# A change to a kernel

A Trainium2 kernel in raw Bass. Each change is traced through the code before it is run; then its result is given, and at the end why.

## The inputs

From the reference program:

~~~python
kernel_name = 'mk_prb_d1_jaxref_r8_3a6730'
~~~

The reference program's inputs, by name, type and shape:

~~~text
L0_attn_x: float32 [4, 512, 128]
L0_attn_Wqkv: float32 [128, 384]
L0_attn_Wout: float32 [128, 128]
L0_attn_head_scales: float32 [8]
L0_attn_head_dirs: float32 [8, 3]
L0_ffn_wqkv: float32 [2, 128, 1536]
L0_ffn_q_scale: float32 [2, 64]
L0_ffn_k_scale: float32 [2, 64]
L0_ffn_wo: float32 [2, 512, 128]
L0_ffn_ln_g: float32 [2, 128]
L0_ffn_ln_b: float32 [2, 128]
L0_ffn_w1: float32 [2, 128, 682]
L0_ffn_b1: float32 [2, 682]
L0_ffn_w2: float32 [2, 341, 128]
L0_ffn_b2: float32 [2, 128]
~~~

## The kernel

This version passes the check below. Parts that the changes do not touch are left out, as marked.

~~~python
from contextlib import ExitStack
import numpy as np
import concourse.bass as bass
from concourse import mybir
F32 = mybir.dt.float32
BF16 = mybir.dt.bfloat16
ALU = mybir.AluOpType
ACT = mybir.ActivationFunctionType
AX = mybir.AxisListType
P = 128
B, T, D = 4, 512, 128
NT = T // P
EPS = 1e-5
NEG = -1e30
# ... lines 15 to 19 left out
DEPTH, FH, FD, WIN = 2, 8, 64, 64
INNER = FH * FD
NP = FH // 2
HID = int(D * 4 * 2 / 3)
CH = [(c, min(P, HID - c)) for c in range(0, HID, P)]
QK_SCALE = 8.0
NB = 2
TURNS = B // NB
GROUPS = [(l, bb) for l in range(DEPTH) for bb in range(NB)]
TILES = [(l, bb, t) for l, bb in GROUPS for t in range(NT)]
NTL = len(TILES)
RING = 7
def max_units(g):
    h = GH * g
    return ([([h + i], 3) for i in range(4)] + [([h + i], 2) for i in range(4)]
            + [([h, h + 1], 1), ([h + 2, h + 3], 1), ([h, h + 1, h + 2, h + 3], 0)])
def exp_units(g):
    h = GH * g
# ... lines 38 to 43 left out
def fillers():
    out = []
    for bb in range(NB):
        out += [("mmax", bb, g, k) for g in range(2) for k in range(NU)] + [("mmaxT", bb)]
    for bb in range(NB):
        for g in range(2):
            out += [("mexp", bb, g, k) for k in range(6)] + [("mpv", bb, g, 0)]
            out += [("mexp", bb, g, k) for k in range(6, 10)] + [("mpv", bb, g, 1)]
            out += [("mexp", bb, g, 10), ("mpv", bb, g, 2), ("mpv", bb, g, 3), ("mden", bb, g)]
        out += [("mout", bb)]
    return out
def order():
    out = [("xT", bb) for bb in range(NB)]
# ... lines 57 to 63 stand in the diff
        last = NT * gi + NT - 1
        for at, what in ((last + 2, "wo"), (last + 3, "mean"), (last + 3, "var"), (last + 3, "rstd"),
# ... lines 66 to 107 stand in the diff
    m[IDENT] = k == n
    m[MEAN] = 1.0 / D
    m[DEN] = k == 32 * (n // 32) + MD
    m[CAUS] = np.where(n <= k, 0.0, NEG)
    m[CAUST] = np.where(n >= k, 0.0, NEG)
# ... lines 113 to 124 stand in the diff
    freqs = t[:, None] * (f(1.0) / f(10000.0) ** (half / f(FD)))[None, :]
    base = (half + f(0.4 * FD)) / f(1.4 * FD)
    scale = base[None, :] ** ((t - T // 2) / f(WIN // 2))[:, None]
    cos, sin, scale = (np.concatenate([a, a], 1).astype(f) for a in (np.cos(freqs), np.sin(freqs), scale))
    sin[:, :FD // 2] *= -1
    rope = np.stack([cos * scale * f(QK_SCALE), sin * scale * f(QK_SCALE), cos / scale, sin / scale]).astype(f)
    return m, rope
def build(nc, x, Wqkv, Wout, head_scales, head_dirs, wqkv, q_scale, k_scale, wo, ln_g, ln_b, w1, b1, w2, b2,
          consts, rope, out):
    steps = order()
    unit, nth, count = {}, {}, {}
    for st in steps:
        for i in range(UNITS[st[0]]):
            unit[st + (i,)] = len(unit)
            nth[st + (i,)] = count.get(st[0], 0)
            count[st[0]] = nth[st + (i,)] + 1
    by_number = list(unit)
    with ExitStack() as ctx:
        def sb(name, shape, dt=F32):
            return ctx.enter_context(nc.sbuf_tensor(name, shape, dt))
        def sem(name):
            return ctx.enter_context(nc.semaphore(name))
        ps = ctx.enter_context(nc.psum_tensor("ps", [P, RING, 512], F32))
        spill = nc.dram_tensor("spill", (NB, 2, P, 3, T), BF16, kind="Internal").ap()
        acc = ctx.enter_context(nc.psum_tensor("acc", [P, 512], F32))
        cf = sb("cf", [P, CAUS, P])
        cb = sb("cb", [P, N_CONST, P], BF16)
        identf, identb = cf[:, IDENT, :], cb[:, IDENT, :]
        Wm = sb("Wm", [P, 3 * D])
# ... lines 154 to 172 left out
        xT = sb("xT", [P, NB, T])
        hT = sb("hT", [P, NB, T])
# ... lines 175 to 186 left out
        ss = sb("ss", [P, 2, 2 * FH])
        ssc = sb("ssc", [P, 2, 2 * FH])
        rn = sb("rn", [P, 2, 2 * FH])
        qkn = sb("qkn", [P, 2, 2 * FH, FD])
        qk = sb("qk", [P, 2 * FH, FD])
# ... lines 192 to 206 stand in the diff
        vl = sb("vl", [P, NT])
# ... lines 208 to 214 stand in the diff
        rest = gl
        staged = pm[:, :, :].rearrange("p k n -> p (k n)")[:, 0:(N_CONST - CAUS) * P]\
            .rearrange("p (c n) -> p c n", n=P)
        rp = oT[:, :, :].rearrange("p c n -> p (c n)")[:, 0:4 * NT * FD]\
# ... lines 219 to 223 left out
        s_pset = sem("pool_prologue")
        go_pool, go_act, go_dve, go_pe = (sem(f"counts_at_zero_{e}") for e in ("pool", "act", "dve", "pe"))
        s_over = sem("turn_over")
        done = {k: sem("pe_" + k) for k in count}
# ... lines 228 to 256 left out
        s_ssc = sem("win_sumsq_clamped")
        s_rn = sem("win_rnorm")
        s_qkn = sem("win_qk_normed")
        s_rc = sem("rope_cos")
        s_rs = sem("rope_sin")
        s_qk = sem("rope_sum")
        s_va = sem("win_v")
        s_ve = [sem(f"win_v_even_in{t}") for t in range(NT)]
# ... lines 265 to 275 stand in the diff
        s_vl = sem("ln_var")
        s_rl = sem("ln_rstd")
# ... lines 278 to 286 left out
        def turn_ends(eng, go):
            eng.drain().then_inc(s_over, 1)
            eng.wait_ge(go, 1)
            eng.sem_clear(go)
        def bank(st, i):
            return ps[:, unit[st + (i,)] % RING, :]
        def last_read(u):
            kind, a, i = u[0], u[1], u[-1]
            if kind == "xT":
                return s_xT, a + 1
            if kind == "mqkv":
                return (s_re, 2 * a + i + 1) if i < 2 else (s_mv, a + 1)
            if kind == "qkv":
# ... lines 300 to 314 stand in the diff
            if kind == "mean":
                return s_hc, a + 1
            if kind == "var":
                return s_vl, a + 1
            if kind == "rstd":
                return s_hu, a + 1
            if kind == "mlp":
                if i == 2 * NCH:
                    l, bb = GROUPS[a]
                    return (s_xT, NB * (l + 1) + bb + 1) if l + 1 < DEPTH else (s_y1, bb + 1)
                return (s_uu, NCH * a + i // 2 + 1) if i % 2 else (s_gl, NCH * a + i // 2 + 1)
            if kind == "mmax":
                return s_mmx, nth[u] + 1
            if kind == "mmaxT":
                return s_mmT, a + 1
            if kind == "mexp":
                return s_pm, nth[u] + 1
            if kind == "mden":
                return s_mrec, nth[u] + 1
            if kind == "mout":
                return s_aT, a + 1
            assert kind == "yT"
            return s_yo, a + 1
        def emptied(st, i):
            n = unit[st + (i,)]
            return last_read(by_number[n - RING]) if n >= RING else (done[st[0]], 0)
        def filled(st, i):
            return done[st[0]], nth[st + (i,)] + 1
        def tile_of(n):
            l, bb, t = TILES[n]
            return l, bb, t, n // NT
# ... lines 346 to 356 left out
        for l in range(DEPTH):
# ... lines 358 to 364 left out
            for i, a in ((0, ln_g), (1, ln_b), (2, b2)):
                loads.append((col[:, l, i:i + 1], a[l, :].rearrange("(p a) -> p a", a=1)))
        for h in range(MH):
# ... lines 368 to 381 stand in the diff
                        .then_inc(s_x[bb], 16)
                for st in steps:
                    kind = st[0]
                    if kind == "mqkv":
                        bb = st[1]
                        for w in range(2):
                            sp.wait_ge(s_p2, 2 * bb + w + 1)
                            sp.dma_start(spill[bb, w], part[:, bb, w, :, :]).then_inc(s_spill[bb], 16)
                        sp.wait_ge(s_spill[bb], 32)
# ... lines 391 to 396 left out
                    elif kind == "mmaxT":
                        bb = st[1]
                        sp.wait_ge(s_mmT, bb + 1)
                        for p in range(3):
                            for i in range(NT):
                                r = NT * MH * p + MH * i
                                sp.dma_start(stq[KS + p:KS + p + 1, bb, :, P * i:P * i + P],
                                                 mmT[r:r + MH, bb, :]).then_inc(s_mst[bb], 16)
                    elif kind == "qkv":
# ... lines 406 to 415 stand in the diff
                        sp.wait_ge(s_yo, bb + 1)
                        sp.dma_start(out[turn * NB + bb].rearrange("(t p) d -> p t d", p=P),
                                         yo[:, bb, :, :]).then_inc(s_out[bb], 16)
                for bb in range(NB):
                    sp.wait_ge(s_out[bb], 16)
                sp.wait_ge(s_over, 4)
                sp.sem_clear(of_a_turn)
                for go in (go_pool, go_act, go_dve, go_pe):
                    sp.drain().then_inc(go, 1)
        @block.gpsimd
        def _(pool):
            pool.memset(WoE[:, :, :], 0.0).then_inc(s_wclr, 1)
# ... lines 428 to 442 stand in the diff
                    for j in range(2):
                        for hf in range(2):
                            a = 32 * (hf if j == 0 else 1 - hf)
                            pool.tensor_tensor(
                                rt[:, l, 2 * w + j, :, 32 * hf:32 * hf + 32],
                                rp[:, 2 * w + j, :, 32 * hf:32 * hf + 32],
                                qs[:, l, w:w + 1, a:a + 32].to_broadcast([P, NT, 32]), ALU.mult)\
                                    .then_inc(s_pset, 1)
            pool.wait_ge(s_pset, N_PSET)
            with pool.Fori(0, TURNS) as turn:
                for st in steps:
                    kind = st[0]
                    if kind == "xT" and st[1] == 0:
                        for bb in range(NB):
# ... lines 457 to 468 stand in the diff
                            hs = slice(FH * w, FH * w + FH)
# ... lines 470 to 478 stand in the diff
                    elif kind == "rstd":
                        gi = st[1]
                        pool.wait_ge(s_vl, gi + 1)
                        pool.wait_ge(done["rstd"], gi)
                        pool.tensor_tensor(rl[:, :], vl[:, :], mhalf[:, 0:NT], ALU.pow).then_inc(s_rl, 1)
                    elif kind == "mean":
# ... lines 485 to 488 left out
                        pool.tensor_tensor(hq[:, :], hc[:, :], hc[:, :], ALU.mult).then_inc(s_hq, 1)
                    elif kind == "mden":
# ... lines 491 to 493 left out
                        pool.tensor_tensor(oraw[:, g, :], oraw[:, g, :], mrec[:, :], ALU.mult).then_inc(s_on, 1)
                turn_ends(pool, go_pool)
# ... lines 496 to 502 stand in the diff
            with act.Fori(0, TURNS) as turn:
                for st in steps:
                    kind = st[0]
                    if kind == "hT":
# ... lines 507 to 511 left out
                    elif kind == "h2":
# ... lines 513 to 515 left out
                        act.wait_ge(done["qkv"], 3 * NT * (gi + 1))
                        shift(bb, s_hs)
                    elif kind == "mqkv":
                        bb = st[1]
                        for w in range(2):
                            act.wait_ge(*filled(st, w))
                            src = bank(st, w)
                            act.activation(part[:, bb, w, 0, :], src, ACT.Copy).then_inc(s_p0, 1)
                        act.wait_ge(*filled(st, 2))
                        src = bank(st, 2)
                        act.activation(mv[:, bb, :, :, 0:MD],
                                           src.rearrange("p (t h d) -> p t h d", t=NT, h=MH), ACT.Copy)\
                                               .then_inc(s_mv, 1)
                    elif kind == "ropeT":
                        n = st[1]
# ... lines 531 to 542 stand in the diff
                        n = st[1]
                        l, bb, t, gi = tile_of(n)
                        for w in range(2):
                            act.wait_ge(*filled(st, w))
                            src = bank(st, w)
                            act.wait_ge(s_ss, n)
                            act.activation(sq[:, FH * w:FH * w + FH, :],
                                               src.rearrange("p (h d) -> p h d", h=FH), ACT.Square)\
# ... lines 551 to 585 stand in the diff
                        for c, (c0, r) in enumerate(CH):
                            act.wait_ge(*filled(st, 2 * c))
# ... lines 588 to 592 left out
                    elif kind == "mexp":
                        _, bb, g, k = st
                        hs, J = exp_units(g)[k]
                        wd = len(hs) * (T - P * J)
                        act.wait_ge(*filled(st, 0))
                        src = bank(st, 0)
                        act.wait_ge(s_mpv, NT * (2 * bb + g) + (k >= NPM))
                        act.activation(pm[:, k % NPM, 0:wd], src[:, 0:wd], ACT.Exp).then_inc(s_pm, 1)
                    elif kind == "mmaxT":
                        bb = st[1]
                        act.wait_ge(*filled(st, 0))
                        src = bank(st, 0)[:, 0:P // 2].bitcast(BF16)
                        act.activation(mmT[:, bb, :], src, ACT.Copy).then_inc(s_mmT, 1)
                    elif kind == "mout":
                        bb = st[1]
                        act.wait_ge(*filled(st, 0))
                        src = bank(st, 0)
                        act.activation(aT[:, bb, :], src, ACT.Copy).then_inc(s_aT, 1)
                turn_ends(act, go_act)
        @block.vector
        def _(dve):
            dve.wait_ge(s_load, 16 * N_LOADS)
            dve.tensor_copy(cb[:, 0:CAUS, :], cf[:, :, :]).then_inc(s_dset, 1)
            dve.tensor_copy(cb[:, CAUS:N_CONST, :], staged).then_inc(s_dset, 1)
            wk = Wm[:, D:2 * D].rearrange("p (h d) -> p h d", h=MH)
            wk2 = Wk2[:, :].rearrange("p (h d) -> p h d", h=MH)
            dve.tensor_tensor(wdot[:, :, :], wk[:, :, 0:3], dirs[:, :, :], ALU.mult).then_inc(s_dset, 1)
# ... lines 620 to 631 left out
            def split(src, p0, rest_, p1, p2, s, n):
                dve.tensor_copy(p0, src).then_inc(s, 1)
                dve.wait_ge(s, n + 1)
                dve.tensor_tensor(rest_, src, p0, ALU.subtract).then_inc(s, 1)
                dve.wait_ge(s, n + 2)
                dve.tensor_copy(p1, rest_).then_inc(s, 1)
                dve.wait_ge(s, n + 3)
                dve.tensor_tensor(p2, rest_, p1, ALU.subtract).then_inc(s, 1)
            with dve.Fori(0, TURNS) as turn:
                for st in steps:
                    kind = st[0]
                    if kind == "xT":
# ... lines 644 to 661 left out
                        dve.wait_ge(*filled(st, 0))
                        src = bank(st, 0)
                        dve.tensor_copy(xT[:, bb, :], src).then_inc(s_xT, 1)
                    elif kind == "mqkv":
                        bb = st[1]
                        for w in range(2):
                            i = 2 * bb + w
                            dve.wait_ge(*filled(st, w))
# ... lines 670 to 674 left out
                            dve.wait_ge(s_re, i + 1)
                            dve.tensor_copy(part[:, bb, w, 1, :], rest[:, w, :]).then_inc(s_p1, 1)
# ... lines 677 to 737 stand in the diff
                        dve.wait_ge(*filled(st, 0))
                        src = bank(st, 0)
                        dve.wait_ge(s_hT, 2 * (NB * l + bb) + 2)
                        dve.wait_ge(done["mqkv"], 3 * NB)
                        dve.tensor_tensor(xT[:, bb, :], src, xT[:, bb, :], ALU.add).then_inc(s_x1, 1)
                    elif kind == "mean":
                        gi = st[1]
                        bb = GROUPS[gi][1]
                        dve.wait_ge(*filled(st, 0))
                        src = bank(st, 0)
                        dve.wait_ge(done["mlp"], (2 * NCH + 1) * gi)
                        dve.tensor_tensor(hc[:, :], hT[:, bb, :], src, ALU.subtract).then_inc(s_hc, 1)
                    elif kind == "var":
                        gi = st[1]
                        dve.wait_ge(*filled(st, 0))
# ... lines 753 to 755 left out
                    elif kind == "rstd":
                        gi = st[1]
                        l, bb = GROUPS[gi]
                        dve.wait_ge(*filled(st, 0))
                        src = bank(st, 0)
                        dve.wait_ge(s_hq, gi + 1)
                        dve.tensor_tensor(hc[:, :], hc[:, :], src, ALU.mult).then_inc(s_hu, 1)
                        dve.wait_ge(s_hu, gi + 1)
                        dve.tensor_scalar(hc[:, :], hc[:, :], col[:, l, 0:1], col[:, l, 1:2],
                                          ALU.mult, ALU.add).then_inc(s_hn, 1)
                    elif kind == "mlp":
                        gi = st[1]
                        l, bb = GROUPS[gi]
                        for c, (c0, r) in enumerate(CH):
                            dve.wait_ge(*filled(st, 2 * c + 1))
# ... lines 771 to 781 left out
                    elif kind == "mmax":
                        _, bb, g, k = st
                        hs, I = max_units(g)[k]
# ... lines 785 to 787 left out
                        dve.tensor_reduce(mmx[:, bb, I, hs[0]:hs[-1] + 1], src, AX.X, ALU.max,
                                              negate=True).then_inc(s_mmx, 1)
# ... lines 790 to 817 left out
        def _(pe):
# ... lines 819 to 821 left out
            def mm(o, a, b, start=True, stop=True):
                return pe.matmul(o, a, b, start=start, stop=stop)
            with pe.Fori(0, TURNS) as turn:
                for st in steps:
                    kind = st[0]
                    if kind == "xT":
                        bb = st[1]
                        pe.wait_ge(*emptied(st, 0))
# ... lines 830 to 834 left out
                    elif kind == "mqkv":
                        bb = st[1]
                        pe.wait_ge(s_xT, bb + 1)
                        pe.wait_ge(*emptied(st, 0))
                        mm(bank(st, 0), Wm[:, 0:D], xT[:, bb, :]).then_inc(done[kind], 1)
                        pe.wait_ge(*emptied(st, 1))
                        mm(bank(st, 1), Wk2[:, :], xT[:, bb, :]).then_inc(done[kind], 1)
                        pe.wait_ge(*emptied(st, 2))
# ... lines 843 to 846 left out
                    elif kind == "qkv":
# ... lines 848 to 850 left out
                        for w in range(3):
                            pe.wait_ge(*emptied(st, w))
# ... lines 853 to 855 left out
                    elif kind == "ropeT":
                        n = st[1]
                        pe.wait_ge(s_qk, n + 1)
                        for w in range(2):
                            pe.wait_ge(*emptied(st, w))
                            o = bank(st, w)
                            for c in range(NP):
                                h = FH * w + 2 * c
# ... lines 864 to 870 stand in the diff
                        pe.wait_ge(s_kT, n + 1)
# ... lines 872 to 938 stand in the diff
                        l, bb = GROUPS[gi]
                        pe.wait_ge(*emptied(st, 0))
                        o = bank(st, 0)
                        pe.wait_ge(s_oT, NT * (gi + 1))
# ... lines 943 to 945 left out
                    elif kind == "mean":
                        gi = st[1]
                        bb = GROUPS[gi][1]
                        pe.wait_ge(*emptied(st, 0))
                        o = bank(st, 0)
                        pe.wait_ge(s_hs, 2 * gi + 2)
                        mm(o, cf[:, MEAN, :], hT[:, bb, :]).then_inc(done[kind], 1)
                    elif kind == "var":
                        gi = st[1]
                        pe.wait_ge(*emptied(st, 0))
# ... lines 956 to 960 left out
                    elif kind == "rstd":
                        gi = st[1]
                        pe.wait_ge(*emptied(st, 0))
# ... lines 964 to 968 left out
                    elif kind == "mlp":
# ... lines 970 to 972 left out
                        for c, (c0, r) in enumerate(CH):
                            for i, first in ((0, HID + c0), (1, c0)):
                                pe.wait_ge(*emptied(st, 2 * c + i))
# ... lines 976 to 983 left out
                    elif kind == "mmax":
                        _, bb, g, k = st
                        hs, I = max_units(g)[k]
# ... lines 987 to 1002 left out
                    elif kind == "mexp":
                        _, bb, g, k = st
                        hs, J = exp_units(g)[k]
# ... lines 1006 to 1055 left out
def kernel(**inputs):
# ... lines 1057 to 1063 left out
    for name, a in given:
        arrays[f"in_{name}_dram"] = a
        args.append(nc.dram_tensor(f"in_{name}_dram", a.shape, _mybir.dt.from_np(a.dtype),
                                   kind="ExternalInput").ap())
    args.append(nc.dram_tensor("out_0_dram", (B, T, D), _mybir.dt.float32, kind="ExternalOutput").ap())
# ... lines 1069 to 1071 left out
~~~

## The check

Each version is built for the chip and then run in the instruction-level simulator with its race detector on. The run must end, and the outputs must be finite and agree with the reference within bounds. A version can fail by a data race, a semaphore race, a deadlock, NaN or inf, wrong values, a read of memory that it has not written, or a refusal by the build. The simulator fills memory that was never written with NaN and refuses most reads of bytes that still belong to an earlier tile. The race detector takes semaphore waits and drains, with what follows from them, as order. Queue order serves between TensorE's matmuls and transposes, except in the row-tile case below; on another engine it does not order a compute instruction's write after an earlier compute instruction's read, whatever the distance. It also counts as data races, when nothing orders them, two engines on one PSUM bank and 32-partition quadrant, reads included; two matmuls from different row tiles of one tiling mode into one bank and quadrant; and two Pool instructions in which different Q7 cores both read or both write the same 16 partitions, the cores being counted from each operand's start partition. A wait on an engine's compute instruction covers its earlier compute instructions. Most reads of SBUF or PSUM bytes last written under another tensor's name are refused, padding included.

## Change 1, to the kernel above

~~~diff
--- before.py
+++ after.py
@@ -57,7 +57,7 @@
     out += [("hT", 0, bb) for bb in range(NB)]
     out += [("mqkv", bb) for bb in range(NB)]
     fill = fillers()
-    slots = NTL + 3
+    slots = NTL + 2
     per = -(-len(fill) // (2 * (slots - FIRST_FILL + 1)))
     tail = {}
     for gi in range(len(GROUPS)):
@@ -66,42 +66,47 @@
                          (last + 4, "mlp")):
             tail.setdefault(min(at, slots), []).append((what, gi))
     for s in range(slots + 1):
+        late = tail.get(s, [])
+        if s < NTL:
+            out.append(("qkv", s))
         if 0 <= s - 1 < NTL:
             out.append(("ropeT", s - 1))
         if s < NTL:
-            out.append(("qkv", s))
+            out.append(("sums", s))
         if 0 <= s - 2 < NTL:
             out.append(("pv", s - 2))
-        late = tail.get(s, [])
         out += [x for x in late if x[0] == "mean"]
-        if 0 <= s - 1 < NTL:
-            out.append(("smax", s - 1))
-        if 0 <= s - 2 < NTL:
-            out.append(("oT", s - 2))
         if s >= FIRST_FILL:
             out += fill[:per]
             fill = fill[per:]
+        if 0 <= s - 1 < NTL:
+            out += [("score", s - 1), ("exp", s - 1)]
+        if s < NTL:
+            out.append(("norm", s))
         out += [x for x in late if x[0] in ("wo", "var")]
-        if 0 <= s - 1 < NTL:
-            out.append(("smaxT", s - 1))
         if s >= FIRST_FILL:
             out += fill[:per]
             fill = fill[per:]
+        if 0 <= s - 1 < NTL:
+            out.append(("weights", s - 1))
         out += [("h2", gi) for what, gi in late if what == "wo"]
+        if s < NTL:
+            out.append(("rope", s))
         out += [x for x in late if x[0] == "rstd"]
+        if 0 <= s - 1 < NTL:
+            out.append(("wT", s - 1))
         out += [x for x in late if x[0] == "mlp"]
-        if 0 <= s - 1 < NTL:
-            out.append(("sexp", s - 1))
         out += [("hT", GROUPS[gi][0] + 1, GROUPS[gi][1]) for what, gi in late
                 if what == "mlp" and GROUPS[gi][0] + 1 < DEPTH]
     assert not fill
     out += [("yT", bb) for bb in range(NB)]
     return out
-UNITS = {"xT": 1, "mqkv": 3, "qkv": 3, "ropeT": 2, "smax": 2, "smaxT": 1, "sexp": 2, "pv": 2, "oT": 1,
+UNITS = {"xT": 1, "mqkv": 3, "qkv": 3, "ropeT": 2, "score": 2, "wT": 2, "pv": 1,
          "wo": 1, "mean": 1, "var": 1, "rstd": 1, "mlp": 2 * len(CH) + 1, "yT": 1, "mmax": 1, "mmaxT": 1,
-         "mexp": 1, "mpv": 0, "hT": 0, "h2": 0, "mden": 1, "mout": 1}
-IDENT, MEAN, DEN, CAUS, CAUST, WIN1, WINT, WINTE, WIN0, WINT0, COMBO = range(11)
-N_CONST = COMBO + 2 * NP
+         "mexp": 1, "mpv": 0, "hT": 0, "h2": 0, "sums": 0, "norm": 0, "rope": 0, "exp": 0, "weights": 0,
+         "mden": 1, "mout": 1}
+IDENT, MEAN, DEN, CAUS, CAUST, WIN1, WINE, WIN0 = range(8)
+N_CONST = WIN0 + 1
 def constants():
     m = np.zeros((N_CONST, P, P), np.float32)
     k, n = np.arange(P)[:, None], np.arange(P)[None, :]
@@ -113,12 +118,8 @@
     i = k % WIN
     win = np.where(np.where(n < WIN, n >= i, n - WIN <= i), 0.0, NEG)
     m[WIN1] = win
-    m[WINT] = win.T
-    m[WINTE] = np.roll(win.T, WIN, axis=0)
-    m[WIN0] = np.where(n < WIN, NEG, win)
-    m[WINT0] = np.where(k >= WIN, NEG, m[WINTE])
-    for c in range(2 * NP):
-        m[COMBO + c] = (k < 6 * NP) & (k % (2 * NP) == c)
+    m[WINE] = np.roll(win, WIN, axis=1)
+    m[WIN0] = np.where(n < WIN, m[WINE], NEG)
     f = np.float32
     half = np.arange(0, FD, 2).astype(f)
     t = np.arange(T).astype(f)
@@ -192,15 +193,13 @@
         rs = sb("rs", [P, 2 * FH, FD])
         bdq = sb("bdq", [P, 2, NP, 2, 2, WIN])
         kT = sb("kT", [P, NP, WIN + T])
-        va = sb("va", [P, NT, FH, FD + 1])
-        ve = sb("ve", [P, NT, FH, FD + 1])
+        va = sb("va", [P, NT, FH, FD])
+        ve = sb("ve", [P, NT, FH, FD])
         wmx = sb("wmx", [P, 2, 2 * NP])
-        wmr = sb("wmr", [P, 2, 2 * NP])
-        wm3 = sb("wm3", [P, 2, P], BF16)
-        wmT = sb("wmT", [P, 2, P], BF16)
-        pw = sb("pw", [P, 2, NP, 2, WIN])
-        wrec = sb("wrec", [P, 2, FH])
-        otok = sb("otok", [P, 2, FH, FD])
+        pw = sb("pw", [P, 2, NP, P])
+        wsum = sb("wsum", [P, 2, 2 * NP])
+        wrec = sb("wrec", [P, 2, 2 * NP])
+        pT = sb("pT", [P, 2, NP, 2, WIN])
         oT = sb("oT", [P, NP, T])
         hc = sb("hc", [P, T])
         hq = sb("hq", [P, T])
@@ -208,7 +207,7 @@
         rl = sb("rl", [P, NT])
         mhalf = sb("mhalf", [P, 2 * FH])
         gl = sb("gl", [P, len(CH), T])
-        xn = otok[:, :, :, :].rearrange("p b h d -> p (b h d)").rearrange("p (b t d) -> p b t d", b=NB, t=NT)
+        xn = pT[:, :, :, :, :].rearrange("p w c a i -> p (w c a i)").rearrange("p (b t d) -> p b t d", b=NB, t=NT)
         yo = xn
         part = pm[:, :, :].rearrange("p k n -> p (k n)")[:, 0:NB * 3 * T].bitcast(BF16)\
             .rearrange("p (b w r n) -> p b w r n", b=NB, w=2, r=3)
@@ -265,11 +264,10 @@
         s_bdq = sem("win_qT")
         s_kT = sem("win_kT")
         s_wmx = sem("win_max")
-        s_wm = sem("win_max_parts")
-        s_wmT = sem("win_max_rows")
         s_pw = sem("win_exp")
         s_wrec = sem("win_recip")
-        s_ot = sem("win_o")
+        s_wn = sem("win_weights")
+        s_pT = sem("win_weightsT")
         s_oT = sem("win_oT")
         s_hc = sem("ln_centered")
         s_hq = sem("ln_squares")
@@ -300,15 +298,11 @@
                 return (s_qkn, 2 * a + i + 1) if i < 2 else (s_va, a + 1)
             if kind == "ropeT":
                 return (s_bdq, 2 * a + 2) if i == 0 else (s_kT, a + 1)
-            if kind == "smax":
-                return s_wmx, 2 * a + i + 1
-            if kind == "smaxT":
-                return s_wmT, a + 1
-            if kind == "sexp":
-                return s_pw, 2 * a + i + 1
+            if kind == "score":
+                return s_pw, NP * (2 * a + i + 1)
+            if kind == "wT":
+                return s_pT, 2 * a + i + 1
             if kind == "pv":
-                return s_ot, 2 * a + i + 1
-            if kind == "oT":
                 return s_oT, a + 1
             if kind == "wo":
                 return s_x1, a + 1
@@ -368,14 +362,14 @@
             g, i = h // GH, h % GH
             loads.append((WoE[32 * i:32 * i + MD, g, :], Wout[MD * h:MD * h + MD, :]))
         N_LOADS = len(loads)
-        N_DSET, N_PSET = 8, 10 + 8 * DEPTH
+        N_DSET, N_PSET = 8, 8 + 8 * DEPTH
         block = ctx.enter_context(nc.Block())
         @block.sync
         def _(sp):
             sp.wait_ge(s_wclr, 1)
             for dst, src in loads:
                 sp.dma_start(dst, src).then_inc(s_load, 16)
-            sp.wait_ge(s_pset, 9)
+            sp.wait_ge(s_pset, 7)
             with sp.Fori(0, TURNS) as turn:
                 for bb in range(NB):
                     sp.dma_start(xtok[:, bb, :, :], x[turn * NB + bb].rearrange("(t p) d -> p t d", p=P))\
@@ -406,10 +400,10 @@
                         n = st[1]
                         l, bb, t, gi = tile_of(n)
                         sp.wait_ge(s_va, n + 1)
-                        sp.wait_ge(done["pv"], max(0, 2 * (n - NT + 1)))
+                        sp.wait_ge(done["pv"], max(0, n - NT + 1))
                         sp.dma_start(ve[0:WIN, t, :, :], va[0:WIN, t, :, :]).then_inc(s_ve[t], 16)
                         if t + 1 < NT:
-                            sp.wait_ge(done["pv"], max(0, 2 * (n - NT + 2)))
+                            sp.wait_ge(done["pv"], max(0, n - NT + 2))
                             sp.dma_start(ve[WIN:P, t + 1, :, :], va[WIN:P, t, :, :]).then_inc(s_ve[t + 1], 16)
                     elif kind == "yT":
                         bb = st[1]
@@ -428,15 +422,13 @@
             pool.memset(hT[:, :, :], 0.0).then_inc(s_pset, 1)
             pool.memset(bdq[:, :, :, :, :, :], 0.0).then_inc(s_pset, 1)
             pool.memset(kT[:, :, 0:WIN], 0.0).then_inc(s_pset, 1)
-            pool.memset(va[:, :, :, FD:FD + 1], 1.0).then_inc(s_pset, 1)
             pool.memset(ve[:, 0, :, :], 0.0).then_inc(s_pset, 1)
-            pool.memset(wm3[:, :, :], 0.0).then_inc(s_pset, 1)
             pool.memset(mhalf[:, :], -0.5).then_inc(s_pset, 1)
             pool.memset(mm3[:, :, :], 0.0).then_inc(s_pset, 1)
             pool.memset(mv[:, :, :, :, MD:32], 1.0).then_inc(s_pset, 1)
-            pool.wait_ge(s_pset, 9)
+            pool.wait_ge(s_pset, 7)
             pool.memset(stk[KS:P, :, :, :], 1.0).then_inc(s_pset, 1)
-            pool.wait_ge(s_pset, 10)
+            pool.wait_ge(s_pset, 8)
             pool.wait_ge(s_load, 16 * N_LOADS)
             for l in range(DEPTH):
                 for w in range(2):
@@ -457,12 +449,14 @@
                             pool.wait_ge(s_vpe, bb + 1)
                             pool.tensor_tensor(rsx[:, bb, :], vpe[:, bb, :], mhalf[:, 0:NT], ALU.pow)\
                                 .then_inc(s_rsx, 1)
-                    elif kind == "qkv":
+                    elif kind == "sums":
+                        n = st[1]
+                        pool.wait_ge(s_ssc, n + 1)
+                        pool.tensor_tensor(rn[:, n % 2, :], ssc[:, n % 2, :], mhalf[:, :], ALU.pow)\
+                            .then_inc(s_rn, 1)
+                    elif kind == "norm":
                         n = st[1]
                         l, bb, t, gi = tile_of(n)
-                        b = n % 2
-                        pool.wait_ge(s_ssc, n + 1)
-                        pool.tensor_tensor(rn[:, b, :], ssc[:, b, :], mhalf[:, :], ALU.pow).then_inc(s_rn, 1)
                         for w in range(2):
                             pool.wait_ge(s_qkn, 2 * n + w + 1)
                             pool.wait_ge(s_qk, n)
@@ -470,9 +464,11 @@
                             for hf in range(2):
                                 lo, hi = 32 * hf, 32 * (1 - hf)
                                 pool.tensor_tensor(
-                                    rs[:, hs, lo:lo + 32], qkn[:, b, hs, hi:hi + 32],
+                                    rs[:, hs, lo:lo + 32], qkn[:, n % 2, hs, hi:hi + 32],
                                     rt[:, l, 2 * w + 1, t:t + 1, lo:lo + 32].to_broadcast([P, FH, 32]),
                                     ALU.mult).then_inc(s_rs, 1)
+                    elif kind == "rope":
+                        n = st[1]
                         pool.wait_ge(s_rs, 4 * n + 4)
                         pool.wait_ge(s_rc, 2 * n + 2)
                         pool.tensor_tensor(qk[:, :, :], qk[:, :, :], rs[:, :, :], ALU.add).then_inc(s_qk, 1)
@@ -496,7 +492,7 @@
         @block.scalar
         def _(act):
             act.wait_ge(s_load, 16 * N_LOADS)
-            act.wait_ge(s_pset, 10)
+            act.wait_ge(s_pset, 8)
             def shift(bb, s):
                 act.activation(hT[0:64, bb, :], xT[0:64, bb, :], ACT.Copy).then_inc(s, 1)
                 act.activation(hT[64:P, bb, 1:T], xT[64:P, bb, 0:T - 1], ACT.Copy).then_inc(s, 1)
@@ -531,12 +527,12 @@
                         l, bb, t, gi = tile_of(n)
                         act.wait_ge(*filled(st, 0))
                         src = bank(st, 0).rearrange("p (c w i) -> p c w i", c=NP, w=2)
-                        act.wait_ge(done["sexp"], max(0, 2 * (n - 1)))
+                        act.wait_ge(done["score"], max(0, 2 * (n - 1)))
                         act.activation(bdq[0:64, n % 2, :, :, 0, :], src[0:64], ACT.Copy).then_inc(s_bdq, 1)
                         act.activation(bdq[64:P, n % 2, :, :, 1, :], src[64:P], ACT.Copy).then_inc(s_bdq, 1)
                         act.wait_ge(*filled(st, 1))
                         src = bank(st, 1)
-                        act.wait_ge(done["sexp"], max(0, 2 * min(n, NT * gi)))
+                        act.wait_ge(done["score"], 2 * min(n, NT * gi))
                         act.activation(kT[:, :, WIN + P * t:WIN + P * (t + 1)],
                                            src.rearrange("p (c i) -> p c i", c=NP), ACT.Copy).then_inc(s_kT, 1)
                     elif kind == "qkv":
@@ -551,35 +547,41 @@
                                                    .then_inc(s_sq, 1)
                         act.wait_ge(*filled(st, 2))
                         src = bank(st, 2)
-                        act.wait_ge(done["pv"], max(0, 2 * (n - NT + 1)))
+                        act.wait_ge(done["pv"], max(0, n - NT + 1))
                         act.wait_ge(s_ve[t], 16 * (2 if t else 1) * gi)
                         if t + 1 < NT:
                             act.wait_ge(s_ve[t + 1], 16 * 2 * gi)
                         act.activation(va[:, t, :, 0:FD], src.rearrange("p (h d) -> p h d", h=FH),
                                            ACT.Copy).then_inc(s_va, 1)
-                    elif kind == "smaxT":
-                        n = st[1]
-                        act.wait_ge(*filled(st, 0))
-                        src = bank(st, 0)[:, 0:P // 2].bitcast(BF16)
-                        act.wait_ge(done["sexp"], max(0, 2 * (n - 1)))
-                        act.activation(wmT[:, n % 2, :], src, ACT.Copy).then_inc(s_wmT, 1)
-                    elif kind == "sexp":
+                    elif kind == "exp":
+                        n = st[1]
+                        b = n % 2
+                        act.wait_ge(done["wT"], 2 * n)
+                        for w in range(2):
+                            act.wait_ge(s_wmx, 2 * n + w + 1)
+                            src = bank(("score", n), w)
+                            for c in range(NP):
+                                k = NP * w + c
+                                act.activation(pw[:, w, c, :], src[:, P * c:P * c + P], ACT.Exp,
+                                               bias=wmx[:, b, k:k + 1], accum_out=wsum[:, b, k:k + 1])\
+                                    .then_inc(s_pw, 1)
+                    elif kind == "wT":
                         n = st[1]
                         for w in range(2):
                             act.wait_ge(*filled(st, w))
                             src = bank(st, w)
-                            act.wait_ge(done["pv"], 2 * n)
-                            act.activation(pw[:, w, :, :, :],
-                                               src.rearrange("p (c a i) -> p c a i", c=NP, a=2), ACT.Exp)\
-                                                   .then_inc(s_pw, 1)
-                    elif kind == "oT":
+                            act.wait_ge(done["pv"], n)
+                            act.activation(pT[:, w, :, :, :],
+                                           src.rearrange("p (c a i) -> p c a i", c=NP, a=2), ACT.Copy)\
+                                .then_inc(s_pT, 1)
+                    elif kind == "pv":
                         n = st[1]
                         l, bb, t, gi = tile_of(n)
                         act.wait_ge(*filled(st, 0))
                         src = bank(st, 0)
                         act.wait_ge(done["wo"], gi)
                         act.activation(oT[:, :, P * t:P * t + P],
-                                           src.rearrange("p (c i) -> p c i", c=NP), ACT.Copy).then_inc(s_oT, 1)
+                                       src.rearrange("p (c i) -> p c i", c=NP), ACT.Copy).then_inc(s_oT, 1)
                     elif kind == "mlp":
                         gi = st[1]
                         l, bb = GROUPS[gi]
@@ -677,61 +679,58 @@
                             dve.wait_ge(s_p1, i + 1)
                             dve.tensor_tensor(part[:, bb, w, 2, :], rest[:, w, :], part[:, bb, w, 1, :],
                                                   ALU.subtract).then_inc(s_p2, 1)
-                    elif kind == "qkv":
-                        n = st[1]
-                        l, bb, t, gi = tile_of(n)
+                    elif kind == "sums":
+                        n = st[1]
                         b = n % 2
                         dve.wait_ge(s_sq, 2 * n + 2)
                         dve.tensor_reduce(ss[:, b, :], sq[:, :, :], AX.X, ALU.add).then_inc(s_ss, 1)
                         dve.wait_ge(s_ss, n + 1)
                         dve.tensor_scalar(ssc[:, b, :], ss[:, b, :], 1e-24, None, ALU.max).then_inc(s_ssc, 1)
+                    elif kind == "norm":
+                        n = st[1]
+                        b = n % 2
                         for w in range(2):
                             hs = slice(FH * w, FH * w + FH)
-                            dve.wait_ge(*filled(st, w))
-                            src = bank(st, w).rearrange("p (h d) -> p h d", h=FH)
+                            src = bank(("qkv", n), w).rearrange("p (h d) -> p h d", h=FH)
                             dve.wait_ge(s_rn, n + 1)
                             dve.wait_ge(s_rs, max(0, 4 * (n - 1)))
                             dve.tensor_tensor(
                                 qkn[:, b, hs, :], src,
                                 rn[:, b, hs].rearrange("p (h a) -> p h a", a=1).to_broadcast([P, FH, FD]),
                                 ALU.mult).then_inc(s_qkn, 1)
+                    elif kind == "rope":
+                        n = st[1]
+                        l, bb, t, gi = tile_of(n)
                         for w in range(2):
                             hs = slice(FH * w, FH * w + FH)
                             dve.wait_ge(s_qkn, 2 * n + w + 1)
                             dve.wait_ge(done["ropeT"], 2 * n)
                             dve.tensor_tensor(
-                                qk[:, hs, :], qkn[:, b, hs, :],
+                                qk[:, hs, :], qkn[:, n % 2, hs, :],
                                 rt[:, l, 2 * w, t:t + 1, :].to_broadcast([P, FH, FD]), ALU.mult)\
-                                    .then_inc(s_rc, 1)
-                    elif kind == "smax":
+                                .then_inc(s_rc, 1)
+                    elif kind == "score":
                         n = st[1]
                         b = n % 2
                         for w in range(2):
                             dve.wait_ge(*filled(st, w))
                             src = bank(st, w).rearrange("p (c j) -> p c j", c=NP)
-                            dve.wait_ge(s_wm, max(0, 4 * (n - 1)))
+                            dve.wait_ge(s_pw, max(0, 2 * NP * (n - 1)))
                             dve.tensor_reduce(wmx[:, b, NP * w:NP * w + NP], src, AX.X, ALU.max,
-                                                  negate=True).then_inc(s_wmx, 1)
-                        dve.wait_ge(s_wmx, 2 * n + 2)
-                        dve.wait_ge(done["smaxT"], max(0, n - 1))
-                        k = 2 * NP
-                        split(wmx[:, b, :], wm3[:, b, 0:k], wmr[:, b, :], wm3[:, b, k:2 * k],
-                              wm3[:, b, 2 * k:3 * k], s_wm, 4 * n)
-                    elif kind == "pv":
+                                              negate=True).then_inc(s_wmx, 1)
+                    elif kind == "weights":
                         n = st[1]
                         b = n % 2
-                        for i in range(2):
-                            dve.wait_ge(*filled(st, i))
-                            src = bank(st, i)[:, 0:4 * (FD + 1)].rearrange("p (h d) -> p h d", h=4)
-                            hs = slice(4 * i, 4 * i + 4)
-                            dve.wait_ge(s_ot, max(0, 2 * (n - 2) + i + 1))
-                            dve.reciprocal(wrec[:, b, hs], src[:, :, FD]).then_inc(s_wrec, 1)
-                            dve.wait_ge(s_wrec, 2 * n + i + 1)
-                            dve.wait_ge(done["oT"], max(0, n - 1))
+                        for w in range(2):
+                            ks = slice(NP * w, NP * w + NP)
+                            dve.wait_ge(s_pw, NP * (2 * n + w + 1))
+                            dve.wait_ge(s_wn, max(0, 2 * n + w - 3))
+                            dve.reciprocal(wrec[:, b, ks], wsum[:, b, ks]).then_inc(s_wrec, 1)
+                            dve.wait_ge(s_wrec, 2 * n + w + 1)
                             dve.tensor_tensor(
-                                otok[:, b, hs, :], src[:, :, 0:FD],
-                                wrec[:, b, hs].rearrange("p (h a) -> p h a", a=1).to_broadcast([P, 4, FD]),
-                                ALU.mult).then_inc(s_ot, 1)
+                                pw[:, w, :, :], pw[:, w, :, :],
+                                wrec[:, b, ks].rearrange("p (c a) -> p c a", a=1).to_broadcast([P, NP, P]),
+                                ALU.mult).then_inc(s_wn, 1)
                     elif kind == "wo":
                         gi = st[1]
                         l, bb = GROUPS[gi]
@@ -864,7 +863,7 @@
                                 i = pe.transpose(o[:, P * c:P * c + P],
                                                  qk[:, h:h + 2, :].rearrange("p h d -> p (h d)"), identf)
                             i.then_inc(done[kind], 1)
-                    elif kind == "smax":
+                    elif kind == "score":
                         n = st[1]
                         l, bb, t, gi = tile_of(n)
                         pe.wait_ge(s_bdq, 2 * n + 2)
@@ -872,67 +871,41 @@
                         for w in range(2):
                             pe.wait_ge(*emptied(st, w))
                             o = bank(st, w)
-                            m = WIN0 if t == 0 and w == 0 else WIN1
-                            mm(o, identb, cb[:, m:m + 1, :].to_broadcast([P, NP, P]), True, False)
-                            for c in range(NP):
-                                k0 = P * t + WIN * w
-                                i = mm(o[:, P * c:P * c + P],
-                                       bdq[:, n % 2, c, w, :, :].rearrange("p a i -> p (a i)"),
-                                       kT[:, c, k0:k0 + P], False, c == NP - 1)
-                            i.then_inc(done[kind], 1)
-                    elif kind == "smaxT":
-                        n = st[1]
-                        pe.wait_ge(*emptied(st, 0))
-                        o = bank(st, 0)
-                        pe.wait_ge(s_wm, 4 * n + 4)
-                        pe.transpose(o[:, 0:P // 2].bitcast(BF16), wm3[:, n % 2, :], identb)\
-                            .then_inc(done[kind], 1)
-                    elif kind == "sexp":
-                        n = st[1]
-                        l, bb, t, gi = tile_of(n)
-                        pe.wait_ge(s_wmT, n + 1)
-                        for w in range(2):
-                            pe.wait_ge(*emptied(st, w))
-                            o = bank(st, w)
-                            m = WINT if w else (WINT0 if t == 0 else WINTE)
+                            m = WIN1 if w else (WINE if t else WIN0)
                             mm(o, identb, cb[:, m:m + 1, :].to_broadcast([P, NP, P]), True, False)
                             for c in range(NP):
                                 k0 = P * t + WIN * w
                                 q = bdq[:, n % 2, c, w, :, :].rearrange("p a i -> p (a i)")
                                 oc = o[:, P * c:P * c + P]
                                 if w:
-                                    mm(oc, kT[:, c, k0:k0 + P], q, False, False)
+                                    i = mm(oc, q, kT[:, c, k0:k0 + P], False, c == NP - 1)
                                 else:
-                                    mm(oc[0:WIN], kT[:, c, k0 + WIN:k0 + P], q, False, False)
-                                    mm(oc[WIN:P], kT[:, c, k0:k0 + WIN], q, False, False)
+                                    mm(oc[:, 0:WIN], q, kT[:, c, k0 + WIN:k0 + P], False, False)
+                                    i = mm(oc[:, WIN:P], q, kT[:, c, k0:k0 + WIN], False, c == NP - 1)
+                            i.then_inc(done[kind], 1)
+                    elif kind == "wT":
+                        n = st[1]
+                        for w in range(2):
+                            pe.wait_ge(*emptied(st, w))
+                            o = bank(st, w)
+                            pe.wait_ge(s_wn, 2 * n + w + 1)
                             for c in range(NP):
-                                i = mm(o[:, P * c:P * c + P], cb[:, COMBO + NP * w + c, :], wmT[:, n % 2, :],
-                                       False, c == NP - 1)
+                                i = pe.transpose(o[:, P * c:P * c + P], pw[:, w, c, :], identf)
                             i.then_inc(done[kind], 1)
                     elif kind == "pv":
                         n = st[1]
                         l, bb, t, gi = tile_of(n)
-                        pe.wait_ge(s_pw, 2 * n + 2)
+                        pe.wait_ge(s_pT, 2 * n + 2)
                         pe.wait_ge(s_va, n + 1)
                         pe.wait_ge(s_ve[t], 16 * (2 if t else 1) * (gi + 1))
-                        for u in range(2):
-                            pe.wait_ge(*emptied(st, u))
-                            o = bank(st, u)
-                            for k in range(4):
-                                h = 4 * u + k
-                                for w, v in ((0, ve), (1, va)):
-                                    i = mm(o[WIN * w:WIN * w + WIN, (FD + 1) * k:(FD + 1) * (k + 1)],
-                                           pw[:, w, h // 2, h % 2, :], v[:, t, h, :])
-                            i.then_inc(done[kind], 1)
-                    elif kind == "oT":
-                        n = st[1]
-                        pe.wait_ge(*emptied(st, 0))
-                        o = bank(st, 0)
-                        pe.wait_ge(s_ot, 2 * n + 2)
+                        pe.wait_ge(*emptied(st, 0))
+                        o = bank(st, 0)
                         for c in range(NP):
-                            i = pe.transpose(o[:, P * c:P * c + P],
-                                             otok[:, n % 2, 2 * c:2 * c + 2, :].rearrange("p h d -> p (h d)"),
-                                             identf)
+                            for w, v in ((0, ve), (1, va)):
+                                for a in range(2):
+                                    i0 = P * c + WIN * w
+                                    i = mm(o[FD * a:FD * a + FD, i0:i0 + WIN], v[:, t, 2 * c + a, :],
+                                           pT[:, w, c, a, :])
                         i.then_inc(done[kind], 1)
                     elif kind == "wo":
                         gi = st[1]
~~~

### Trace

1. The diff, hunk by hunk.
 - `order()`: `slots` becomes `NTL + 2`. The sequence per slot s is now `qkv s`, `ropeT s-1`, `sums s`, `pv s-2`, `mean`, fillers, `score s-1`, `exp s-1`, `norm s`, `wo`/`var`, fillers, `weights s-1`, `h2`, `rope s`, `rstd`, `wT s-1`, `mlp`, `hT`.
 - `UNITS`: `score` 2, `wT` 2, `pv` 1; `sums`, `norm`, `rope`, `exp`, `weights` 0. These index the seven banks of `ps`.
 - Constants: `WINE` and `WIN0` replace the transposed masks and `COMBO`.
 - Buffers: `va`/`ve` lose the ones column; `pw` is [P,2,4,128]; `wsum` and `pT` are new; `xn`/`yo` now view `pT`.
 - Semaphores: `s_wn` and `s_pT` in; `s_wm`, `s_wmT` and `s_ot` out.
 - `last_read`: `score` is released by `s_pw`, `wT` by `s_pT`, `pv` by `s_oT`.
 - SP and Pool prologue: the thresholds 9 and 10 become 7 and 8; the `pv` counts are halved.
 - Pool: the old `qkv` body is split into `sums`, `norm`, `rope`.
 - ACT: `exp` with `accum_out`, `wT` copies, `pv` copies to `oT`.
 - DVE: `sums`, `norm`, `rope`, `score` maximum, `weights` scaling.
 - PE: `score`, `wT` transposes, and `pv` directly transposed.

2. Prologue counts. The printed early memsets that increment `s_pset` are `hT`, `bdq`, `kT`, `ve`, `mhalf`, `mm3`, `mv`: seven. The `stk` memset is the eighth. The rest is 2·2·2 products per layer, 8·DEPTH, so `N_PSET = 8 + 8 * DEPTH` matches. This closes.

3. Is a `norm` read of PSUM unordered, since DVE no longer waits on `filled(qkv)`? `dve.wait_ge(s_rn, n + 1)` follows Pool's wait on `s_ssc`, which follows DVE's `dve.wait_ge(s_sq, 2 * n + 2)`. ACT incremented `s_sq` for both halves after `act.wait_ge(*filled(st, w))`. The matmuls and ACT's reads of both banks are therefore before DVE's read. Closed by the `s_rn` wait.

4. Does rewriting `qkn[:, b]` at n overtake DVE's `rope` read at n-2? Pool's `rope` n-2 waited on `s_rc` at 2(n-2)+2, and Pool's `sums` n comes later and increments `s_rn`, for which DVE waits. Pool's own reads of that half are covered by `s_rs >= 4(n-1)`. Closed. `rs` is guarded by `s_qk >= n`, and `qk` by `done["ropeT"] >= 2n`.

5. `exp` reads the score bank without its own `filled` wait. It waits on `s_wmx`, which DVE increments after reading the filled bank, so PE's write and DVE's read both come first. `pw` is rewritten only after `done["wT"] >= 2n`; that also implies `weights` n-1, so `wsum[b]` and `wrec[b]` of n-2 have been consumed. All four heads pairs per w get a maximum and a sum at k = 4w + c, eight columns. Closes.

6. New operands. `pT` holds 2·4·2·64 = 1024 floats per partition, and `xn` needs 2·4·128 = 1024, so the view fits. `pv` outputs start at partitions 0 and 64, both column tile positions; its contraction is over 128 rows. `va`'s 64 columns are fully written by ACT, `ve[:, 0]` is memset, the rest comes by DMA. The masks: for w = 0 the key halves are swapped (`kT` at k0+64 to columns 0:64), and `WINE` is rolled by 64 to agree. No refusal or wrong value shows here.

7. Ring occupancy, the place where the reordering matters. `bank` uses `unit % RING` with `RING = 7`, and `emptied` makes unit n wait for `last_read(by_number[n - RING])`. For `qkv`, that is `(s_qkn, 2 * a + i + 1) if i < 2`, which only DVE's `norm` a increments.
 Let U be the first unit of `qkv s`. Slot s then allocates: `qkv s` U, U+1, U+2; `ropeT s-1` U+3, U+4; `pv s-2` U+5 when s ≥ 2; any `mean` and fillers; then `score s-1`.

8. Slot 0. `qkv 0` takes U..U+2. No rope transpose or score exists, and `norm 0` can follow `sums 0` on DVE. If fillers do not start yet, nothing blocks: `s_qkn` reaches 2.

9. Slot 1, without fillers. `qkv 1` takes U..U+2, `ropeT 0` U+3 and U+4, and there is no `pv`. `score 0` takes U+5 and U+6. Their predecessors are U-2 and U-1, the last units before this slot. Those are `qkv 0`'s units 1 and 2, released by `norm 0` and the `va` copy. `norm 1` then runs and `s_qkn` reaches 4. `wT 0` at U+7 and U+8 needs `s_qkn` 3 and 4, and DVE does `norm 1` before `weights 0`, so this slot completes.

10. Slot 2, without fillers. `qkv 2` takes U..U+2, `ropeT 1` U+3 and U+4, `pv 0` U+5, `score 1` w=0 U+6, and w=1 U+7. No `mean` falls here: the first tail has last = 3, and `mean` is at 6.
 On PE, `score` runs `pe.wait_ge(*emptied(st, w))`. For w=1 the unit is U+7, whose predecessor is U, namely `("qkv", 2, 0)`. The wait is therefore `s_qkn >= 2*2 + 0 + 1 = 5`.
 `s_qkn` stands at 4 after `norm 0` and `norm 1`. The fifth increment is DVE's `norm 2`, w=0.

11. Could DVE reach `norm 2` first? In `order()`, `out += [("score", s - 1), ("exp", s - 1)]` stands before `out.append(("norm", s))`. DVE walks the same `steps` in order, and its `score` body contains `dve.wait_ge(*filled(st, w))` for w = 0 and 1. For w=1 this is `done["score"] >= 4`, an increment made only by PE's last matmul of `score 1` w=1, which comes after the PE wait of step 10.
 So PE waits for DVE's `norm 2`, and DVE waits for PE's `score 1` w=1. Both streams issue in order, so neither can pass its wait. Nothing else increments `s_qkn` or `done["score"]`.

12. Do fillers break the cycle? The value of `FIRST_FILL` is left out, but fillers add units ahead of `score`, never fewer. Each `mmax` takes a unit, and its reader on DVE also waits before `norm s`. With fillers in slot 2, some unit at or before `score 1` w=1 still lands on U+7 and waits for `s_qkn >= 5`. PE is then stuck before `score 1` w=1 is complete, and DVE still cannot pass `score 1`. A start at slot 1 only brings the blockage forward. The cycle stands in every case.

13. Is another fault certain earlier? The accesses of slots 0 to 2 traced in steps 3 to 6 are ordered, and the left-out lines are mostly old code. The later `ve` thresholds (`n - NT + 1` with one `pv` unit per tile) agree with the new count, and act only from tile 4.

14. Forecast. The certain fault is the cycle in slot 2 at the latest: seven banks hold `qkv 2`, `ropeT 1`, `pv 0` and the first score bank, and the second score bank reuses the one that `norm 2` has yet to read. It depends on no timing. No race, refusal or unwritten read was found that must come before it, so the expected failure is a deadlock.

Verdict before the run: it deadlocks (chance of passing: 3 in 100).

### Result

The version deadlocked.

~~~text
DeadlockException: Deadlock detected!
simulate(): machine quiescent with 31 timeline(s) still parked — deadlock:
  core 0 I-1532: parked on SemWait { wait: SyncWait { sync_type: semaphore, id: 113, ant_name: Some("pe_score"), wait_mode: sem_ge_imm, wait_value: Some(4), wait_reg: None }, receive_overhead_ns: 11 }
  core 0 I-168: parked on SemWait { wait: SyncWait { sync_type: semaphore, id: 166, ant_name: Some("win_v"), wait_mode: sem_ge_imm, wait_value: Some(4), wait_reg: None }, receive_overhead_ns: 0 }
  core 0 I-2387: parked on SemWait { wait: SyncWait { sync_type: semaphore, id: 162, ant_name: Some("win_qk_normed"), wait_mode: sem_ge_imm, wait_value: Some(5), wait_reg: None }, receive_overhead_ns: 29 }
  core 0 I-333: parked on SemWait { wait: SyncWait { sync_type: semaphore, id: 162, ant_name: Some("win_qk_normed"), wait_mode: sem_ge_imm, wait_value: Some(5), wait_reg: None }, receive_overhead_ns: 8 }
  core 0 I-650: parked on SemWait { wait: SyncWait { sync_type: semaphore, id: 173, ant_name: Some("win_max"), wait_mode: sem_ge_imm, wait_value: Some(4), wait_reg: None }, receive_overhead_ns: 8 }
[cut]
~~~

## Trying a fix

Steps 10 and 11 found it: `pe_score` at 4 is DVE's wait in `score 1`, while `win_qk_normed` at 5 is awaited by PE, for bank U+7, and by Pool's `norm 2`. `norm` must precede every step that can take U+7, fillers included.

~~~diff
--- before.py
+++ after.py
@@ -73,5 +73,5 @@
             out.append(("ropeT", s - 1))
         if s < NTL:
-            out.append(("sums", s))
+            out += [("sums", s), ("norm", s)]
         if 0 <= s - 2 < NTL:
             out.append(("pv", s - 2))
@@ -82,6 +82,4 @@
         if 0 <= s - 1 < NTL:
             out += [("score", s - 1), ("exp", s - 1)]
-        if s < NTL:
-            out.append(("norm", s))
         out += [x for x in late if x[0] in ("wo", "var")]
         if s >= FIRST_FILL:
~~~

Between `qkv s` and `norm s` only the two `ropeT` units remain, so no unit that reuses a bank of `qkv s` stands before its reader. `norm s` needs only `sums s` and Pool's work of earlier slots, so no new cycle shows; the `qkn`, `rs` and `rn` waits keep their order. The remaining risk is a fault that the deadlock hid in the new `exp`, `wT` or `pv` code, or in left-out lines. Chance of passing: 83 in 100.

The patched version passed the check.

The pass confirms that reading the `qkv` banks earlier ends the cycle; it proves no layout of the left-out lines, and the patched version was not run on a chip. The patch cures the fault. It gives up `norm s` behind `score s-1`. "every step" is too strong: VectorE's read need only stand before its first wait that depends on U+7 or a later unit. `pv s-2` takes U+5, and VectorE never itself waits for it. After `pv s-2`, ahead of `mean`, would be another place for `norm s`.

## Why change 1 failed

The deciding rule comes from the code: each engine meets its waits in the printed order, and `emptied` looks back `RING` units. Before the change VectorE read the `qkv` banks inside its `qkv` step, ahead of `smax`, so no wait for a unit after those of the same `qkv` step stood in front of that read. A chip would likely hang too: the Trainium skill's page on debugging hangs lists an unsatisfiable set of semaphore waits as a cause (not run).

The trace in hindsight. The forecast was right. Steps 10 and 11 decided it and hold. Steps 8 to 10 assumed no fillers, since `FIRST_FILL` is left out, and step 12 covered the other case. The result settles that doubt for slot 2: the parked `pe_score` value is 4 and not 3, so the first score unit had completed and no filler unit came before it. The patched version passed, so no second fault that this check finds lay behind the deadlock.

To carry over. When a step that reads a shared ring bank is moved later in the common order, count the units allocated between the bank's fill and that read. If the count, without the bank's own unit, reaches the ring size before the read, check whether the reading engine must first wait, itself or through another engine, for the unit that reuses the bank or for a later one.
